# A change to a kernel

A Trainium2 kernel in raw Bass. Each change is traced through the code before it is run; then its result is given, and at the end why.

## The inputs

The reference program's inputs, by name, type and shape:

~~~text
L0_attn_x: float32 [8, 512, 256]
L0_attn_w_dq: float32 [192, 256]
L0_attn_w_uq: float32 [256, 192]
L0_attn_w_dkv: float32 [64, 256]
L0_attn_w_uk: float32 [256, 64]
L0_attn_w_uv: float32 [256, 64]
L0_attn_w_qr: float32 [1024, 192]
L0_attn_w_kr: float32 [1024, 256]
L0_attn_w_out: float32 [256, 256]
L0_ffn_gate_weight: float32 [32, 256]
L0_ffn_gate_up_proj: float32 [32, 192, 256]
L0_ffn_down_proj: float32 [32, 256, 96]
L0_ffn_merge_groups: int32 [32]
L0_ffn_dominant_experts: int32 [8]
L0_c: float32 [8, 256]
L0_wmod: float32 [256, 1536]
~~~

## The kernel

This version passes the check below. Parts that the changes do not touch are left out, as marked.

~~~python
from contextlib import ExitStack
import numpy as np
import concourse.bass as bass
from concourse import mybir
ALU = mybir.AluOpType
ACT = mybir.ActivationFunctionType
AX_X = mybir.AxisListType.X
F32 = mybir.dt.float32
F32R = mybir.dt.float32r
BF16 = mybir.dt.bfloat16
I32 = mybir.dt.int32
P = 128
B, S, E = 8, 512, 256
H, HD, RD = 16, 16, 64
HALF = RD // 2
CQ, CKV = 192, 64
HG = 4
NG = H // HG
DK = RD + HD
TT = S // P
EC = E // P
SCALE = float(1.0 / np.sqrt(DK))
EPS = 1e-5
NX, TOPK, G, FI = 32, 8, 8, 96
FT = G * FI // P
NROPE = 2 * P
NQ = NG * NROPE + H * HD
MASKED = -1.0e30
PT_N = [S - j * P for j in range(TT)]
PT_OFF = [sum(HG * n for n in PT_N[:j]) for j in range(TT)]
PT_COLS = sum(HG * n for n in PT_N)
ST_JOBS = [(0, 0, 1), (0, 1, 1), (0, 2, 1), (0, 3, 1), (1, 0, 1), (1, 1, 1), (1, 2, 1), (1, 3, 1),
           (2, 0, 2), (2, 2, 2), (3, 0, 4)]
NST = len(ST_JOBS)
MAX_JOBS = []
for _h in (0, 2):
    MAX_JOBS += [[(_h, 3)], [(_h, 0), (_h, 2)], [(_h + 1, 3)], [(_h + 1, 0), (_h + 1, 2)], [(_h, 1), (_h + 1, 1)]]
NMAX = len(MAX_JOBS)
MAX_FROM = 4
FULL_RING, PROB_RING, OT_BANKS = 4, 2, 2
FUSE = [(c, at, min(512, NQ - at)) for c in range(EC) for at in range(0, NQ, 512)]
def project_steps(ahead, g, between=()):
    out = [("rope", ahead, g, 0), *between, ("rope", ahead, g, 1)]
    if g % 2 == 0:
        out.append(("content", ahead, g))
    return out + [("heads", ahead, g)]
def attend_steps(g, maxima):
    out, at = [], 0
    for n in range(NST):
        out.append(("score", 0, g, n))
        if n in (7, 9, 10):
            out.append(("value", 0, g, ST_JOBS[n][0] - 1))
        if n >= MAX_FROM:
            take = (len(maxima) * (n - MAX_FROM + 1)) // (NST - MAX_FROM)
            out += maxima[at:take]
            at = take
    return out + [("value", 0, g, TT - 1)]
def all_maxima(ahead, g):
    return [("maxima", ahead, g, i) for i in range(NMAX)]
def setup_steps():
    out = [("stats1", 0), ("mod",), ("gates",), ("norm1", 0), ("turn1", 0, 0), ("turn1", 0, 1)]
    out += [("fuse", i) for i in range(len(FUSE))]
    out += [("latent", 0)] + project_steps(0, 0) + [("values", 0, 0), ("values", 0, 1)]
    return out + all_maxima(0, 0) + project_steps(0, 1) + [("shift", 0, 0), ("split_ffn",)]
def body_steps(last):
    def next_batch(*steps):
        return [] if last else list(steps)
    out = [("loads", 0)] + next_batch(("load_next", 1)) + attend_steps(0, all_maxima(0, 1))
    out += project_steps(0, 2, [("shift", 0, 1)]) + [("attn_out", 0, 0)]
    out += next_batch(("stats1", 1)) + attend_steps(1, all_maxima(0, 2))
    out += project_steps(0, 3, [("shift", 0, 2)]) + [("attn_out", 0, 1)]
    out += next_batch(("norm1", 1)) + attend_steps(2, all_maxima(0, 3)) + [("attn_out", 0, 2)]
    out += next_batch(("turn1", 1, 0), ("turn1", 1, 1)) + [("shift", 0, 3)]
    out += next_batch(("latent", 1), *project_steps(1, 0))
    out += attend_steps(3, next_batch(*all_maxima(1, 0))) + [("attn_out", 0, 3)]
    out += next_batch(("values", 1, 0), ("values", 1, 1), ("rope", 1, 1, 0))
    out += [("mix", 0, 0), ("mix", 0, 1), ("stats2", 0), ("norm2", 0)]
    out += next_batch(("shift", 1, 0), ("rope", 1, 1, 1), ("heads", 1, 1))
    out += [("turn2", 0, 0), ("turn2", 0, 1), ("logits", 0, 0), ("logits", 0, 1), ("top", 0)]
    out += [("gate", 0, 0), ("up", 0, 0), ("gate", 0, 1), ("up", 0, 1), ("turn_w", 0)]
    for k in range(2, FT):
        out += [("weigh", 0, k - 2), ("gate", 0, k), ("up", 0, k)]
    return out + [("weigh", 0, FT - 2), ("weigh", 0, FT - 1), ("down", 0, 0), ("down", 0, 1), ("store", 0)]
def banks_of(step):
    kind = step[0]
    if kind in ("rope", "content"):
        return 2
    return int(kind in ("mod", "gates", "turn1", "turn2", "fuse", "latent", "values", "maxima", "shift", "mix",
                        "logits", "gate", "up", "turn_w", "weigh", "down"))
def ring_places(steps):
    place, n = {}, 0
    for s in steps:
        for i in range(banks_of(s)):
            place[(*s, i) if banks_of(s) > 1 else s] = n
            n += 1
    return place, n
SETUP, FIRST, LAST = setup_steps(), body_steps(False), body_steps(True)
PLACES = {}
for _name, _steps in (("setup", SETUP), ("body", FIRST), ("last", LAST)):
    PLACES[_name] = ring_places(_steps)
NSETUP, NBODY = PLACES["setup"][1], PLACES["body"][1]
assert NBODY % FULL_RING == 0
class Count:
    def __init__(self, sem, per, by=1):
        self.sem, self.per, self.by = sem, per, by
    def at(self, b, ahead, k):
        return b * (self.per * self.by) + (ahead * self.per + k + 1) * self.by
def block_program(nc, x, wu_t, w_dq, wk_t, wdkv_t, wuk_t, wuv_t, wo_p, gw_t, gup_t, dn_t, groups, chosen,
                  c_t, wmod, cos_t, sin_t, out):
    gates_dram = nc.dram_tensor("gates_scratch", [B, 2 * E], F32, kind="Internal").ap()
    ctx = ExitStack()
    with ctx:
        def sb(name, shape, dt=F32):
            return ctx.enter_context(nc.sbuf_tensor(name, shape, dt))
        def sem(name):
            return ctx.enter_context(nc.semaphore(name))
        wq_hi, wq_lo = sb("wq_hi", [P, EC, NQ], F32R), sb("wq_lo", [P, EC, NQ], F32R)
        wk_hi, wk_lo = sb("wk_hi", [P, EC, NG * NROPE], F32R), sb("wk_lo", [P, EC, NG * NROPE], F32R)
        wd_hi, wd_lo = sb("wd_hi", [P, EC, CKV], F32R), sb("wd_lo", [P, EC, CKV], F32R)
        gu_hi, gu_lo = sb("gu_hi", [P, EC, 2 * G * FI], F32R), sb("gu_lo", [P, EC, 2 * G * FI], F32R)
        gw_hi, gw_lo = sb("gw_hi", [P, EC, NX], F32R), sb("gw_lo", [P, EC, NX], F32R)
# ... lines 122 to 131 left out
        xn = sb("xn", [P, TT, E])
        xr = sb("xr", [P, TT, E])
        hf = sb("hf", [P, EC, S])
# ... lines 135 to 138 left out
        rot = sb("rot", [P, 2, 4, S])
        con = sb("con", [P, 2, S])
        qh = sb("qh", [P, 2, HG, S], F32R)
        kh = sb("kh", [P, 2, HG, S], F32R)
        pt = sb("pt", [P, PT_COLS])
        act = pt[:, 0:FT * S].rearrange("p (k s) -> p k s", k=FT)
        on = sb("on", [P, NG, S])
        small = sb("small", [P, 256])
        norm_bc, norm_r = hf[:, 0, :], hf[:, 1, :]
        sum2 = hf[:, 0, :].rearrange("p (t e) -> p t e", t=2)
        th = on[:, 0:2, :]
        wT = sb("wT", [2 * NX, S], F32R)
        mcol = sb("mcol", [P, 2, HG * TT])
        nm = sb("nm", [HG * TT, 2, P])
        stat, mv = small[:, 0:24].rearrange("p (t k) -> p t k", t=TT), small[:, 24:32].rearrange("p (t k) -> p t k", t=TT)
# ... lines 154 to 161 left out
        gid = small[0:2 * NX, 100:101]
        idx_sb = sb("idx_sb", [1, G], I32)
        grp_i = sb("grp_i", [2 * NX, 1], I32)
        gclamp = on[0:B, 2:4, :]
        wmod_st = pt[:, 0:EC * 6 * E].rearrange("p (c n) -> p c n", c=EC)
        wk_st = pt[:, EC * 6 * E:EC * 6 * E + 2 * NG * NROPE].rearrange("p (c n) -> p c n", c=EC)
        gu_st = pt[:, 0:EC * 2 * G * FI].rearrange("p (c n) -> p c n", c=EC)
        rot_flat = rot[:, :, :, :].rearrange("p a b s -> p (a b s)")
        wu_st = rot_flat[:, 0:2 * NQ].rearrange("p (c n) -> p c n", c=2)
        wdq_st = rot_flat[:, 2 * NQ:2 * NQ + 2 * E].rearrange("p (c n) -> p c n", c=2)
        wd_st = rot_flat[:, 3200:3200 + EC * CKV].rearrange("p (c n) -> p c n", c=EC)
        gw_st = rot_flat[:, 3400:3400 + EC * NX].rearrange("p (c n) -> p c n", c=EC)
        gnum = on[:, :, :].rearrange("p a s -> p (a s)")[:, 0:G * FI]
        full = [ctx.enter_context(nc.psum_tensor(f"full{i}", [P, 512], F32)) for i in range(FULL_RING)]
        prob = [ctx.enter_context(nc.psum_tensor(f"prob{i}", [P, 512], F32)) for i in range(PROB_RING)]
        ot = [ctx.enter_context(nc.psum_tensor(f"ot{i}", [P, 512], F32)) for i in range(OT_BANKS)]
# ... lines 178 to 182 left out
        gates_stored = sem("gates_stored")
        stored = Count(sem("stored"), 1, 16)
        NHD = 6
        heads_loaded = [Count(sem(f"heads_loaded{i}"), NG // 2, 16 * NHD) for i in range(2)]
        shift_loaded = [Count(sem(f"shift_loaded{i}"), NG // 2, 16 * HG) for i in range(2)]
        full_sem, prob_sem = sem("full_filled"), sem("prob_filled")
        prob_filled = Count(prob_sem, NG * NST)
        value_added = Count(sem("value_added"), NG * TT)
        stats_read = [Count(sem(f"stats{i}_read"), 1) for i in (1, 2)]
# ... lines 192 to 195 left out
        lo_ready = [Count(sem(f"h{i}_lo_ready"), EC) for i in (1, 2)]
# ... lines 197 to 200 left out
        attn_ready = Count(sem("attn_ready"), NG)
        mix_gated = Count(sem("mix_gated"), 2)
        mix_added = Count(sem("mix_added"), 2)
# ... lines 204 to 215 left out
        inner_ready = Count(sem("inner_ready"), FT)
        down_gated = Count(sem("down_gated"), 2)
        down_added = Count(sem("down_added"), 2)
        dve_setup = sem("dve_setup")
        keys_split, key_ones = sem("keys_split"), sem("key_ones")
# ... lines 221 to 235 left out
        def full_value(b, part, place):
            if part == "setup":
                return place + 1
            return b * NBODY + (NSETUP + place + 1)
        def bank(part, place):
            return full[(place if part == "setup" else NSETUP + place) % FULL_RING]
        def wait_full(e, b, part, step):
            place = PLACES[part][0][step]
            e.wait_ge(full_sem, full_value(b, part, place))
            return bank(part, place)
        def wait(e, count, b, ahead, k):
            v = count.at(b, ahead, k)
            if not isinstance(v, int) or v > 0:
                e.wait_ge(count.sem, v)
        def wait_alone(e, count, b, ahead, k):
            wait(e, count, b, ahead, k)
            e.sem_inc(waits_passed, 1)
# ... lines 253 to 271 left out
        ORDER = {part: sorted(PLACES[part][0], key=PLACES[part][0].get) for part in PLACES}
        SETUP_READ = {("mod",): 2, ("gates",): 4, **{("fuse", i): 6 + i for i in range(6)}}
        def take_bank(e, b, part, step):
            place = PLACES[part][0][step]
            back = place - FULL_RING
            if back >= 0:
                prev, shift = ORDER[part][back], 0
            elif part == "setup":
                prev = None
            elif isinstance(b, int) and b == 0:
                prev, shift = ORDER["setup"][back], 0
            else:
                prev, shift = ORDER["body"][back], -1
            if prev is not None:
                if prev in SETUP_READ:
                    e.wait_ge(dve_setup, SETUP_READ[prev])
                else:
                    count, ahead, k = reader(prev)
                    wait(e, count, b, ahead + shift, k)
            return bank(part, place)
        def parts(program):
            def run(e):
                program(e, 0, "setup", SETUP)
                program(e, 0, "body", FIRST)
                with e.Fori(1, B - 1) as b:
                    program(e, b, "body", FIRST)
                program(e, B - 1, "last", LAST)
            return run
        def head_value(b, ahead, g):
            ahead, g = ahead + g // NG, g % NG
            return g % 2, ahead, g // 2
        def wait_parity(e, counts, b, ahead, g):
            par, ahead, k = head_value(b, ahead, g)
            wait(e, counts[par], b, ahead, k)
        block = ctx.enter_context(nc.Block())
        @block.sync
        def _(sp):
            def x_rows(b, ahead):
                return x[bass.ds(b + ahead, 1), :, :].rearrange("o (t p) e -> p (o t) e", p=P)
# ... lines 311 to 327 left out
            sp.dma_start(idx_sb[:, :], chosen).then_inc(ld_idx, 16)
            sp.wait_ge(ld_idx, 16)
            sp.wait_ge(dve_setup, 4)
            for g in range(G):
                xp = sp.value_load(idx_sb[0:1, g:g + 1], min_val=0, max_val=NX - 1)
                src = gup_t[bass.ds(xp, 1), :, :].rearrange("o (c p) n -> p (o c) n", p=P)
                for half in range(2):
                    at = half * G * FI + g * FI
                    sp.dma_start(gu_st[:, :, at:at + FI], src[:, :, half * FI:(half + 1) * FI]).then_inc(ld_ffn, 16)
                for r in range(0, FI, 32):
                    row = g * FI + r
                    sp.dma_start(dn[row % P:row % P + 32, row // P, :],
                                 dn_t[bass.ds(xp, 1), r:r + 32, :].rearrange("o r e -> (o r) e")).then_inc(ld_ffn, 16)
            sp.dma_start(gates_dram, gclamp[:, 0, :]).then_inc(gates_stored, 16)
            sp.wait_ge(gates_stored, 16)
            sp.wait_ge(key_ones, 1)
            def program(sp, b, part, steps):
                for step in steps:
                    kind, ahead = step[0], step[1] if len(step) > 1 else 0
                    if kind == "heads":
                        g = step[2]
                        par, head_ahead, k = head_value(b, ahead, g)
                        wait_alone(sp, prob_filled, b, ahead, (g - 2) * NST + NST - 1)
                        for t, dst in ((0, kh), (1, qh)):
                            wait_alone(sp, rope_ready, b, ahead, 2 * g + t)
                            wait_alone(sp, con_ready, b, ahead, 2 * (g // 2) + t)
                            for half, slot in ((0, 0), (1, 3)):
                                sp.dma_start(dst[half * HALF:(half + 1) * HALF, par, :, :].bitcast(F32),
                                             rot[:, t, slot, :]).then_inc(heads_loaded[par].sem, 16)
                            row = (g % 2) * HG * HD
                            sp.dma_start(dst[RD:DK, par, :, :].bitcast(F32), con[row:row + HG * HD, t, :])\
                              .then_inc(heads_loaded[par].sem, 16)
                    elif kind == "shift":
                        g = step[2]
                        wait_alone(sp, nm_ready, b, ahead, g)
                        for h in range(HG):
                            sp.dma_start(qh[DK:DK + 1, g % 2, h, :].bitcast(F32).rearrange("o (q t) -> o q t", q=TT),
                                         nm[h * TT:(h + 1) * TT, g % 2, :]).then_inc(shift_loaded[g % 2].sem, 16)
                    elif kind == "loads":
                        wait_alone(sp, stored, b, ahead - 1, 0)
                        wait_alone(sp, down_gated, b, ahead - 1, 1)
                        sp.dma_start(xr[:, :, :], x_rows(b, ahead)).then_inc(res_loaded.sem, 16)
                        sp.dma_start(gate_bc[:, :], gates_dram[bass.ds(b + ahead, 1), :].broadcast_to([P, 2 * E]))\
                          .then_inc(gate_loaded.sem, 16)
                    elif kind == "load_next":
                        if isinstance(b, int) and b == 0:
                            sp.wait_ge(full_sem, full_value(0, "setup", PLACES["setup"][0][("turn1", 0, 1)]))
                        else:
                            sp.wait_ge(full_sem, full_value(b, "body", PLACES["body"][0][("turn2", 0, 1)] - NBODY))
                            sp.sem_inc(waits_passed, 1)
                        sp.dma_start(xn[:, :, :], x_rows(b, ahead)).then_inc(x_loaded.sem, 16)
                    elif kind == "store":
                        wait_alone(sp, down_added, b, ahead, 1)
                        sp.dma_start(out[bass.ds(b + ahead, 1), :, :].rearrange("o (t p) e -> p (o t) e", p=P),
                                     xr[:, :, :]).then_inc(stored.sem, 16)
# ... lines 383 to 385 left out
        def _(pool):
            pool.memset(ident[:, :], 0.0).then_inc(pool_setup, 1)
            pool.memset(mask_qk[:, :], 0.0).then_inc(pool_setup, 1)
            pool.memset(mask_kq[:, :], 0.0).then_inc(pool_setup, 1)
            pool.memset(half_neg[:, :], -0.5)
            pool.memset(vals[:, :, :, :], 1.0)
            pool.wait_ge(pool_setup, 3)
            pool.affine_select(out=ident[:, :], in_=ident[:, :], compare_op=ALU.not_equal, fill=1.0, base=0,
                               pattern=[[-1, P]], channel_multiplier=1).then_inc(pool_setup, 1)
            pool.affine_select(out=mask_qk[:, :], in_=mask_qk[:, :], compare_op=ALU.is_ge, fill=MASKED, base=0,
                               pattern=[[-1, P]], channel_multiplier=1)
            pool.affine_select(out=mask_kq[:, :], in_=mask_kq[:, :], compare_op=ALU.is_ge, fill=MASKED, base=0,
                               pattern=[[1, P]], channel_multiplier=-1)
            pool.iota(gnum.rearrange("p (g i) -> p g i", g=G), pattern=[[1, G], [0, FI]], base=0,
                      channel_multiplier=0, allow_small_or_imprecise_dtypes=True).then_inc(pool_setup, 1)
            pool.wait_ge(pool_setup, 5)
            pool.tensor_copy(ident_b[:, :], ident[:, :]).then_inc(consts_ready, 1)
            def program(pool, b, part, steps):
                for step in steps:
                    kind, ahead = step[0], step[1] if len(step) > 1 else 0
                    if kind in ("norm1", "norm2"):
                        i = int(kind[-1]) - 1
                        wait(pool, var_ready[i], b, ahead, 0)
                        pool.tensor_tensor(rstd, veps, half_neg[:, :], ALU.pow).then_inc(rstd_ready[i].sem, 1)
                    elif kind == "rope":
                        g, t = step[2:]
                        wait(pool, rotated, b, ahead, 2 * g + t)
                        pool.tensor_tensor(rot[:, t, 0, :], rot[:, t, 0, :], rot[:, t, 2, :], ALU.subtract)
                        pool.tensor_tensor(rot[:, t, 3, :], rot[:, t, 3, :], rot[:, t, 1, :], ALU.add)\
                            .then_inc(rope_ready.sem, 1)
            parts(program)(pool)
        @block.scalar
        def _(sc):
# ... lines 419 to 425 left out
            def program(sc, b, part, steps):
                for step in steps:
# ... lines 428 to 433 left out
                    elif kind == "split_ffn":
                        sc.wait_ge(ld_ffn, 16 * 5 * G)
                        for k in range(EC):
                            sc.activation(gu_hi[:, k, :], gu_st[:, k, :], ACT.Copy).then_inc(act_setup, 1)
                        sc.wait_ge(dve_setup, 13)
                    elif kind in ("turn1", "turn2"):
                        i, c = int(kind[-1]) - 1, step[2]
                        if kind == "turn1" and part == "setup" and c == 0:
                            sc.wait_ge(dve_setup, 3)
                        if i == 0:
                            wait(sc, lo_ready[1], b, ahead - 2, c)
                            wait(sc, attn_ready, b, ahead - 1, NG - 2)
                        else:
                            wait(sc, lo_ready[0], b, ahead + 1 if part == "body" else ahead, c)
                            wait(sc, attn_ready, b, ahead, NG - 1)
                        ps = wait_full(sc, b, part, step)
                        sc.activation(hf[:, c, :], ps[:, :], ACT.Identity,
                                      scale=modT[:, 4 * i + 2 + c, bass.ds(b + ahead, 1)],
                                      bias=modT[:, 4 * i + c, bass.ds(b + ahead, 1)]).then_inc(turned[i].sem, 1)
                    elif kind == "latent":
                        wait(sc, vals_ready, b, ahead - 1, 1)
                        ps = wait_full(sc, b, part, step)
                        sc.activation(ckv[:, :], ps[0:CKV, :], ACT.Copy).then_inc(latent_ready.sem, 1)
                    elif kind == "values":
                        i = step[2]
# ... lines 459 to 471 left out
                    elif kind == "shift":
                        g = step[2]
                        par, back, k = head_value(b, ahead - 1, g - 2 + NG)
                        wait(sc, shift_loaded[par], b, back, k)
                        ps = wait_full(sc, b, part, step)
                        sc.activation(nm[:, g % 2, :], ps[0:HG * TT, 0:P], ACT.Copy, scale=-1.0)\
                          .then_inc(nm_ready.sem, 1)
                    elif kind == "score":
                        g, n = step[2:]
                        j, h0, nh = ST_JOBS[n]
                        at, cols = PT_OFF[j] + h0 * PT_N[j], nh * PT_N[j]
                        wait(sc, value_added, b, ahead, (g - 1) * TT + j)
                        wait(sc, prob_filled, b, ahead, g * NST + n)
                        sc.activation(pt[:, at:at + cols], prob[(g * NST + n) % PROB_RING][:, 0:cols], ACT.Exp,
                                      scale=SCALE).then_inc(exp_ready.sem, 1)
# ... lines 487 to 500 left out
        def _(ve):
            chained = [0]
            def chain(instruction):
                chained[0] += 1
                instruction.then_inc(setup_chain, 1)
                ve.wait_ge(setup_chain, chained[0])
            ve.memset(kh[64:96, :, :, :].bitcast(F32), 1.0).then_inc(key_ones, 1)
            ve.wait_ge(act_setup, 1)
            chain(ve.scalar_tensor_tensor(scT[:, :, :], scT[:, :, :], 1.0, ct[:, :, :], ALU.add, ALU.mult))
            ve.tensor_scalar(scT[:, :, :], scT[:, :, :], 0.5, None, ALU.mult).then_inc(dve_setup, 1)
            ve.wait_ge(act_setup, 5)
            ve.tensor_tensor(wd_lo[:, :, :], wd_st, wd_hi[:, :, :], ALU.subtract)
            for k in range(EC):
                ve.tensor_tensor(wk_lo[:, k, :], wk_st[:, k, :], wk_hi[:, k, :], ALU.subtract)
            ve.tensor_tensor(gw_lo[:, :, :], gw_st, gw_hi[:, :, :], ALU.subtract).then_inc(keys_split, 1)
            def program(ve, b, part, steps):
                for step in steps:
# ... lines 518 to 540 left out
                    elif kind == "fuse":
# ... lines 542 to 545 left out
                        ve.tensor_tensor(wq_lo[:, ec, c0:c0 + n], ps[:, 0:n], wq_hi[:, ec, c0:c0 + n],
                                         ALU.subtract).then_inc(dve_setup, 1)
                    elif kind == "split_ffn":
                        for k in range(EC):
                            ve.wait_ge(act_setup, 12 + k)
                            ve.tensor_tensor(gu_lo[:, k, :], gu_st[:, k, :], gu_hi[:, k, :], ALU.subtract)\
                              .then_inc(dve_setup, 1)
                    elif kind in ("stats1", "stats2"):
                        i = int(kind[-1]) - 1
                        src = xr if i else xn
                        if i:
                            wait_alone(ve, mix_added, b, ahead, 1)
                        else:
                            wait_alone(ve, x_loaded, b, ahead, 0)
                        for t in range(TT):
                            last = ve.bn_stats(stat[:, t, :], src[:, t, :])
                        last.then_inc(stats_read[i].sem, 1)
                        wait_alone(ve, stats_read[i], b, ahead, 0)
                        for t in range(TT):
                            last = ve.bn_aggr(mv[:, t, :], stat[:, t, :])
                        last.then_inc(aggregated[i].sem, 1)
                        wait(ve, aggregated[i], b, ahead, 0)
                        ve.tensor_scalar(veps, mv[:, :, 1], EPS, None, ALU.add).then_inc(var_ready[i].sem, 1)
                    elif kind in ("norm1", "norm2"):
                        i = int(kind[-1]) - 1
# ... lines 571 to 576 left out
                    elif kind in ("turn1", "turn2"):
                        i, c = int(kind[-1]) - 1, step[2]
                        hi, lo = ((h1_hi, h1_lo), (h2_hi, h2_lo))[i]
                        wait(ve, turned[i], b, ahead, c)
                        ve.tensor_copy(hi[:, c, :], hf[:, c, :]).then_inc(hi_ready[i].sem, 1)
                        wait(ve, hi_ready[i], b, ahead, c)
                        ve.tensor_tensor(lo[:, c, :], hf[:, c, :], hi[:, c, :], ALU.subtract)\
                          .then_inc(lo_ready[i].sem, 1)
                    elif kind == "rope":
                        g, t = step[2:]
                        if part == "setup" and t == 0:
                            ve.wait_ge(ld_tab, 32)
                        wait_parity(ve, heads_loaded, b, ahead - 1, g - 1 + NG)
                        first = wait_full(ve, b, part, (*step, 0))
                        ve.tensor_tensor(rot[:, t, 0, :], first[:, :], cos_sb[:, :], ALU.mult)
                        ve.tensor_tensor(rot[:, t, 1, :], first[:, :], sin_sb[:, :], ALU.mult)
                        second = wait_full(ve, b, part, (*step, 1))
                        ve.tensor_tensor(rot[:, t, 2, :], second[:, :], sin_sb[:, :], ALU.mult)
                        ve.tensor_tensor(rot[:, t, 3, :], second[:, :], cos_sb[:, :], ALU.mult)\
                          .then_inc(rotated.sem, 1)
# ... lines 597 to 622 left out
                    elif kind == "mix":
# ... lines 624 to 631 left out
                        wait(ve, mix_gated, b, ahead, i)
                        ve.tensor_tensor(xr[:, 2 * i:2 * i + 2, :], xr[:, 2 * i:2 * i + 2, :], sum2[:, :, :], ALU.add)\
                          .then_inc(mix_added.sem, 1)
                        wait(ve, mix_added, b, ahead, i)
                    elif kind == "logits":
                        i = step[2]
                        ps = wait_full(ve, b, part, step)
# ... lines 639 to 686 left out
                    elif kind == "down":
# ... lines 688 to 693 left out
                        ve.tensor_tensor(xr[:, 2 * i:2 * i + 2, :], xr[:, 2 * i:2 * i + 2, :], sum2[:, :, :], ALU.add)\
                          .then_inc(down_added.sem, 1)
                        wait(ve, down_added, b, ahead, i)
            parts(program)(ve)
        @block.tensor
        def _(pe):
            def three(ps, whi, wlo, xhi, xlo):
                for c in range(EC):
                    pe.matmul(ps, wlo(c), xhi(c), start=c == 0, stop=False)
                    pe.matmul(ps, whi(c), xlo(c), start=False, stop=False)
                    last = pe.matmul(ps, whi(c), xhi(c), start=False, stop=c == EC - 1)
                return last
            def columns(hi, lo, c0, n):
                return (lambda c: hi[:, c, c0:c0 + n]), (lambda c: lo[:, c, c0:c0 + n])
            rows1 = (lambda c: h1_hi[:, c, :]), (lambda c: h1_lo[:, c, :])
            rows2 = (lambda c: h2_hi[:, c, :]), (lambda c: h2_lo[:, c, :])
            def program(pe, b, part, steps):
                for step in steps:
# ... lines 712 to 740 left out
                    elif kind in ("turn1", "turn2"):
# ... lines 742 to 746 left out
                        for t in range(TT):
                            last = pe.transpose(ps[:, t * P:(t + 1) * P], xn[:, t, c * P:(c + 1) * P], ident[:, :])
                        last.then_inc(full_sem, 1)
                    elif kind == "latent":
                        if part == "setup":
                            pe.wait_ge(keys_split, 1)
                            pe.wait_ge(ld_small, 16 * 5)
                        wait(pe, lo_ready[0], b, ahead, EC - 1)
                        ps = take_bank(pe, b, part, step)
                        three(ps[0:CKV, :], *columns(wd_hi, wd_lo, 0, CKV), *rows1).then_inc(full_sem, 1)
                    elif kind == "rope":
                        g, t = step[2:]
                        hi, lo = ((wk_hi, wk_lo), (wq_hi, wq_lo))[t]
                        if part == "setup" and t == 1:
                            pe.wait_ge(dve_setup, 11)
                        for half in range(2):
                            ps = take_bank(pe, b, part, (*step, half))
# ... lines 764 to 800 left out
                    elif kind == "score":
# ... lines 802 to 808 left out
                        wait(pe, exp_ready, b, ahead, g * NST + n - PROB_RING)
                        for i in range(nh):
                            h, at = h0 + i, i * PT_N[j]
                            pe.matmul(ps[:, at:at + PT_N[j]], kh[0:DK + 1, par, h, j * P:(j + 1) * P].bitcast(F32),
                                      qh[0:DK + 1, par, h, j * P:S].bitcast(F32), start=True, stop=False)
                            last = pe.matmul(ps[:, at:at + P], ident_b[:, :], mask_kq[:, :], start=False, stop=True)
                        last.then_inc(prob_sem, 1)
                    elif kind == "value":
                        g, j = step[2:]
                        if j == 0:
                            wait(pe, vals_ready, b, ahead, 1)
                            wait(pe, attn_ready, b, ahead, g - OT_BANKS)
                        jobs = [n for n in range(NST) if ST_JOBS[n][0] == j]
                        wait(pe, exp_ready, b, ahead, g * NST + jobs[-1])
                        o = ot[g % OT_BANKS]
                        for h in range(HG):
                            at = PT_OFF[j] + h * PT_N[j]
                            last = pe.matmul(o[32 * h:32 * h + 32, j * P:S], vals[:, j, HG * g + h, :],
                                             pt[:, at:at + PT_N[j]], start=j == 0, stop=j == TT - 1)
                        last.then_inc(value_added.sem, 1)
                    elif kind == "mix":
                        i = step[2]
                        wait(pe, attn_ready, b, ahead, NG - 1)
                        ps = take_bank(pe, b, part, step)
                        for t in range(2):
                            tok = (2 * i + t) * P
                            for g in range(NG):
                                last = pe.matmul(ps[:, t * E:(t + 1) * E], on[:, g, tok:tok + P], wo[:, g, :],
                                                 start=g == 0, stop=g == NG - 1)
                        last.then_inc(full_sem, 1)
                    elif kind == "logits":
                        i = step[2]
                        wait(pe, lo_ready[1], b, ahead, EC - 1)
                        ps = take_bank(pe, b, part, step)
                        for t in range(2):
                            tok = (2 * i + t) * P
                            last = three(ps[:, t * NX:(t + 1) * NX],
                                         lambda c: h2_hi[:, c, tok:tok + P], lambda c: h2_lo[:, c, tok:tok + P],
                                         lambda c: gw_hi[:, c, :], lambda c: gw_lo[:, c, :])
                        last.then_inc(full_sem, 1)
                    elif kind in ("gate", "up"):
                        k = step[2]
                        if isinstance(b, int) and b == 0 and kind == "gate" and k == 0:
                            pe.wait_ge(dve_setup, 13)
                        ps = take_bank(pe, b, part, step)
                        at = (kind == "up") * G * FI + k * P
# ... lines 855 to 861 left out
                    elif kind == "weigh":
# ... lines 863 to 865 left out
                        pe.matmul(ps[:, :], spread[:, k * P:(k + 1) * P], wT[:, :], start=True, stop=True)\
                          .then_inc(full_sem, 1)
                    elif kind == "down":
                        i = step[2]
                        wait(pe, inner_ready, b, ahead, FT - 1)
                        ps = take_bank(pe, b, part, step)
                        for t in range(2):
                            tok = (2 * i + t) * P
                            for k in range(FT):
                                last = pe.matmul(ps[:, t * E:(t + 1) * E], act[:, k, tok:tok + P], dn[:, k, :],
                                                 start=k == 0, stop=k == FT - 1)
                        last.then_inc(full_sem, 1)
            parts(program)(pe)
_OUT = (B, S, E)
def kernel(L0_attn_x, L0_attn_w_dq, L0_attn_w_uq, L0_attn_w_dkv, L0_attn_w_uk, L0_attn_w_uv, L0_attn_w_qr,
# ... lines 881 to 884 left out
    def rope_rows(w):
        w = np.asarray(w)
        return w.reshape(NG, HG, 2, HALF, w.shape[1]).transpose(0, 2, 3, 1, 4).reshape(NG * NROPE, w.shape[1])
    def content_rows(w):
        w = np.asarray(w)
        return w.reshape(NG, HG, HD, w.shape[1]).transpose(0, 2, 1, 3).reshape(H * HD, w.shape[1])
# ... lines 891 to 914 left out
    for name, a in data.items():
        a = np.ascontiguousarray(a)
        arrays[f"{name}_dram"] = a
        args.append(nc.dram_tensor(f"{name}_dram", a.shape, mybir.dt.from_np(a.dtype), kind="ExternalInput").ap())
    out = nc.dram_tensor("out_dram", _OUT, F32, kind="ExternalOutput").ap()
# ... lines 920 to 923 left out
~~~

## The check

Each version is built for the chip and then run in the instruction-level simulator with its race detector on. The run must end, and the outputs must be finite and agree with the reference within bounds. A version can fail by a data race, a semaphore race, a deadlock, NaN or inf, wrong values, a read of memory that it has not written, or a refusal by the build. The simulator fills memory that was never written with NaN and refuses most reads of bytes that still belong to an earlier tile. The race detector takes semaphore waits and drains, with what follows from them, as order. Queue order serves between TensorE's matmuls and transposes, except in the row-tile case below; on another engine it does not order a compute instruction's write after an earlier compute instruction's read, whatever the distance. It also counts as data races, when nothing orders them, two engines on one PSUM bank and 32-partition quadrant, reads included; two matmuls from different row tiles of one tiling mode into one bank and quadrant; and two Pool instructions in which different Q7 cores both read or both write the same 16 partitions, the cores being counted from each operand's start partition. A wait on an engine's compute instruction covers its earlier compute instructions. Most reads of SBUF or PSUM bytes last written under another tensor's name are refused, padding included.

## Change 1, to the kernel above

~~~diff
--- before.py
+++ after.py
@@ -27,8 +27,8 @@
 NQ = NG * NROPE + H * HD
 MASKED = -1.0e30
 PT_N = [S - j * P for j in range(TT)]
-PT_OFF = [sum(HG * n for n in PT_N[:j]) for j in range(TT)]
-PT_COLS = sum(HG * n for n in PT_N)
+PT_OFF = [(j % 2) * HG * PT_N[0] for j in range(TT)]
+PT_COLS = HG * (PT_N[0] + PT_N[1])
 ST_JOBS = [(0, 0, 1), (0, 1, 1), (0, 2, 1), (0, 3, 1), (1, 0, 1), (1, 1, 1), (1, 2, 1), (1, 3, 1),
            (2, 0, 2), (2, 2, 2), (3, 0, 4)]
 NST = len(ST_JOBS)
@@ -36,11 +36,11 @@
 for _h in (0, 2):
     MAX_JOBS += [[(_h, 3)], [(_h, 0), (_h, 2)], [(_h + 1, 3)], [(_h + 1, 0), (_h + 1, 2)], [(_h, 1), (_h + 1, 1)]]
 NMAX = len(MAX_JOBS)
-MAX_FROM = 4
+MAX_FROM = 5
 FULL_RING, PROB_RING, OT_BANKS = 4, 2, 2
 FUSE = [(c, at, min(512, NQ - at)) for c in range(EC) for at in range(0, NQ, 512)]
 def project_steps(ahead, g, between=()):
-    out = [("rope", ahead, g, 0), *between, ("rope", ahead, g, 1)]
+    out = [("rope", ahead, g, 0), ("rotate", ahead, g, 0), *between, ("rope", ahead, g, 1), ("rotate", ahead, g, 1)]
     if g % 2 == 0:
         out.append(("content", ahead, g))
     return out + [("heads", ahead, g)]
@@ -69,18 +69,19 @@
     out += project_steps(0, 2, [("shift", 0, 1)]) + [("attn_out", 0, 0)]
     out += next_batch(("stats1", 1)) + attend_steps(1, all_maxima(0, 2))
     out += project_steps(0, 3, [("shift", 0, 2)]) + [("attn_out", 0, 1)]
-    out += next_batch(("norm1", 1)) + attend_steps(2, all_maxima(0, 3)) + [("attn_out", 0, 2)]
+    out += next_batch(("norm1", 1)) + attend_steps(2, all_maxima(0, 3))
     out += next_batch(("turn1", 1, 0), ("turn1", 1, 1)) + [("shift", 0, 3)]
-    out += next_batch(("latent", 1), *project_steps(1, 0))
+    out += next_batch(("latent", 1), *project_steps(1, 0)) + [("attn_out", 0, 2)]
     out += attend_steps(3, next_batch(*all_maxima(1, 0))) + [("attn_out", 0, 3)]
-    out += next_batch(("values", 1, 0), ("values", 1, 1), ("rope", 1, 1, 0))
+    out += next_batch(("values", 1, 0), ("values", 1, 1), ("rope", 1, 1, 0), ("rotate", 1, 1, 0))
     out += [("mix", 0, 0), ("mix", 0, 1), ("stats2", 0), ("norm2", 0)]
-    out += next_batch(("shift", 1, 0), ("rope", 1, 1, 1), ("heads", 1, 1))
-    out += [("turn2", 0, 0), ("turn2", 0, 1), ("logits", 0, 0), ("logits", 0, 1), ("top", 0)]
-    out += [("gate", 0, 0), ("up", 0, 0), ("gate", 0, 1), ("up", 0, 1), ("turn_w", 0)]
-    for k in range(2, FT):
-        out += [("weigh", 0, k - 2), ("gate", 0, k), ("up", 0, k)]
-    return out + [("weigh", 0, FT - 2), ("weigh", 0, FT - 1), ("down", 0, 0), ("down", 0, 1), ("store", 0)]
+    out += next_batch(("shift", 1, 0), ("rope", 1, 1, 1))
+    out += [("turn2", 0, 0), ("turn2", 0, 1)] + next_batch(("rotate", 1, 1, 1), ("heads", 1, 1))
+    out += [("logits", 0, 0), ("logits", 0, 1), ("top", 0)]
+    out += [("gate", 0, 0), ("up", 0, 0), ("gate", 0, 1), ("up", 0, 1), ("turn_w", 0), ("gate", 0, 2), ("up", 0, 2)]
+    for k in range(3, FT):
+        out += [("weigh", 0, k - 3), ("gate", 0, k), ("up", 0, k)]
+    return out + [("weigh", 0, k) for k in range(FT - 3, FT)] + [("down", 0, 0), ("down", 0, 1), ("store", 0)]
 def banks_of(step):
     kind = step[0]
     if kind in ("rope", "content"):
@@ -144,7 +145,7 @@
         act = pt[:, 0:FT * S].rearrange("p (k s) -> p k s", k=FT)
         on = sb("on", [P, NG, S])
         small = sb("small", [P, 256])
-        norm_bc, norm_r = hf[:, 0, :], hf[:, 1, :]
+        norm_bc, norm_r = sb("norm_bc", [P, S])[:, :], sb("norm_r", [P, S])[:, :]
         sum2 = hf[:, 0, :].rearrange("p (t e) -> p t e", t=2)
         th = on[:, 0:2, :]
         wT = sb("wT", [2 * NX, S], F32R)
@@ -162,16 +163,16 @@
         gid = small[0:2 * NX, 100:101]
         idx_sb = sb("idx_sb", [1, G], I32)
         grp_i = sb("grp_i", [2 * NX, 1], I32)
-        gclamp = on[0:B, 2:4, :]
+        gclamp = rot[0:B, 1, 2:4, :]
         wmod_st = pt[:, 0:EC * 6 * E].rearrange("p (c n) -> p c n", c=EC)
-        wk_st = pt[:, EC * 6 * E:EC * 6 * E + 2 * NG * NROPE].rearrange("p (c n) -> p c n", c=EC)
+        wk_st = on[:, :, :].rearrange("p g s -> p (g s)").rearrange("p (c n) -> p c n", c=EC)
         gu_st = pt[:, 0:EC * 2 * G * FI].rearrange("p (c n) -> p c n", c=EC)
         rot_flat = rot[:, :, :, :].rearrange("p a b s -> p (a b s)")
         wu_st = rot_flat[:, 0:2 * NQ].rearrange("p (c n) -> p c n", c=2)
         wdq_st = rot_flat[:, 2 * NQ:2 * NQ + 2 * E].rearrange("p (c n) -> p c n", c=2)
         wd_st = rot_flat[:, 3200:3200 + EC * CKV].rearrange("p (c n) -> p c n", c=EC)
         gw_st = rot_flat[:, 3400:3400 + EC * NX].rearrange("p (c n) -> p c n", c=EC)
-        gnum = on[:, :, :].rearrange("p a s -> p (a s)")[:, 0:G * FI]
+        gnum = hf[:, :, :].rearrange("p a s -> p (a s)")[:, 0:G * FI]
         full = [ctx.enter_context(nc.psum_tensor(f"full{i}", [P, 512], F32)) for i in range(FULL_RING)]
         prob = [ctx.enter_context(nc.psum_tensor(f"prob{i}", [P, 512], F32)) for i in range(PROB_RING)]
         ot = [ctx.enter_context(nc.psum_tensor(f"ot{i}", [P, 512], F32)) for i in range(OT_BANKS)]
@@ -407,7 +408,7 @@
                         i = int(kind[-1]) - 1
                         wait(pool, var_ready[i], b, ahead, 0)
                         pool.tensor_tensor(rstd, veps, half_neg[:, :], ALU.pow).then_inc(rstd_ready[i].sem, 1)
-                    elif kind == "rope":
+                    elif kind == "rotate":
                         g, t = step[2:]
                         wait(pool, rotated, b, ahead, 2 * g + t)
                         pool.tensor_tensor(rot[:, t, 0, :], rot[:, t, 0, :], rot[:, t, 2, :], ALU.subtract)
@@ -441,11 +442,9 @@
                         if kind == "turn1" and part == "setup" and c == 0:
                             sc.wait_ge(dve_setup, 3)
                         if i == 0:
-                            wait(sc, lo_ready[1], b, ahead - 2, c)
-                            wait(sc, attn_ready, b, ahead - 1, NG - 2)
+                            wait(sc, down_added, b, ahead - 2, 1)
                         else:
-                            wait(sc, lo_ready[0], b, ahead + 1 if part == "body" else ahead, c)
-                            wait(sc, attn_ready, b, ahead, NG - 1)
+                            wait(sc, mix_added, b, ahead, 1)
                         ps = wait_full(sc, b, part, step)
                         sc.activation(hf[:, c, :], ps[:, :], ACT.Identity,
                                       scale=modT[:, 4 * i + 2 + c, bass.ds(b + ahead, 1)],
@@ -480,7 +479,7 @@
                         g, n = step[2:]
                         j, h0, nh = ST_JOBS[n]
                         at, cols = PT_OFF[j] + h0 * PT_N[j], nh * PT_N[j]
-                        wait(sc, value_added, b, ahead, (g - 1) * TT + j)
+                        wait(sc, value_added, b, ahead, g * TT + j - 2)
                         wait(sc, prob_filled, b, ahead, g * NST + n)
                         sc.activation(pt[:, at:at + cols], prob[(g * NST + n) % PROB_RING][:, 0:cols], ACT.Exp,
                                       scale=SCALE).then_inc(exp_ready.sem, 1)
@@ -504,7 +503,8 @@
                 chained[0] += 1
                 instruction.then_inc(setup_chain, 1)
                 ve.wait_ge(setup_chain, chained[0])
-            ve.memset(kh[64:96, :, :, :].bitcast(F32), 1.0).then_inc(key_ones, 1)
+            ve.memset(kh[64:P, :, :, :].bitcast(F32), 1.0)
+            ve.memset(qh[64:P, :, :, :].bitcast(F32), 0.0).then_inc(key_ones, 1)
             ve.wait_ge(act_setup, 1)
             chain(ve.scalar_tensor_tensor(scT[:, :, :], scT[:, :, :], 1.0, ct[:, :, :], ALU.add, ALU.mult))
             ve.tensor_scalar(scT[:, :, :], scT[:, :, :], 0.5, None, ALU.mult).then_inc(dve_setup, 1)
@@ -552,14 +552,11 @@
                               .then_inc(dve_setup, 1)
                     elif kind in ("stats1", "stats2"):
                         i = int(kind[-1]) - 1
-                        src = xr if i else xn
-                        if i:
-                            wait_alone(ve, mix_added, b, ahead, 1)
-                        else:
+                        if i == 0:
                             wait_alone(ve, x_loaded, b, ahead, 0)
-                        for t in range(TT):
-                            last = ve.bn_stats(stat[:, t, :], src[:, t, :])
-                        last.then_inc(stats_read[i].sem, 1)
+                            for t in range(TT):
+                                last = ve.bn_stats(stat[:, t, :], xn[:, t, :])
+                            last.then_inc(stats_read[i].sem, 1)
                         wait_alone(ve, stats_read[i], b, ahead, 0)
                         for t in range(TT):
                             last = ve.bn_aggr(mv[:, t, :], stat[:, t, :])
@@ -582,15 +579,15 @@
                         wait(ve, hi_ready[i], b, ahead, c)
                         ve.tensor_tensor(lo[:, c, :], hf[:, c, :], hi[:, c, :], ALU.subtract)\
                           .then_inc(lo_ready[i].sem, 1)
-                    elif kind == "rope":
+                    elif kind == "rotate":
                         g, t = step[2:]
                         if part == "setup" and t == 0:
                             ve.wait_ge(ld_tab, 32)
                         wait_parity(ve, heads_loaded, b, ahead - 1, g - 1 + NG)
-                        first = wait_full(ve, b, part, (*step, 0))
+                        first = wait_full(ve, b, part, ("rope", *step[1:], 0))
                         ve.tensor_tensor(rot[:, t, 0, :], first[:, :], cos_sb[:, :], ALU.mult)
                         ve.tensor_tensor(rot[:, t, 1, :], first[:, :], sin_sb[:, :], ALU.mult)
-                        second = wait_full(ve, b, part, (*step, 1))
+                        second = wait_full(ve, b, part, ("rope", *step[1:], 1))
                         ve.tensor_tensor(rot[:, t, 2, :], second[:, :], sin_sb[:, :], ALU.mult)
                         ve.tensor_tensor(rot[:, t, 3, :], second[:, :], cos_sb[:, :], ALU.mult)\
                           .then_inc(rotated.sem, 1)
@@ -632,7 +629,11 @@
                         wait(ve, mix_gated, b, ahead, i)
                         ve.tensor_tensor(xr[:, 2 * i:2 * i + 2, :], xr[:, 2 * i:2 * i + 2, :], sum2[:, :, :], ALU.add)\
                           .then_inc(mix_added.sem, 1)
-                        wait(ve, mix_added, b, ahead, i)
+                        wait_alone(ve, mix_added, b, ahead, i)
+                        for t in (2 * i, 2 * i + 1):
+                            last = ve.bn_stats(stat[:, t, :], xr[:, t, :])
+                        if i == 1:
+                            last.then_inc(stats_read[1].sem, 1)
                     elif kind == "logits":
                         i = step[2]
                         ps = wait_full(ve, b, part, step)
@@ -697,8 +698,9 @@
             parts(program)(ve)
         @block.tensor
         def _(pe):
-            def three(ps, whi, wlo, xhi, xlo):
+            def three(ps, whi, wlo, xhi, xlo, ready=lambda c: None):
                 for c in range(EC):
+                    ready(c)
                     pe.matmul(ps, wlo(c), xhi(c), start=c == 0, stop=False)
                     pe.matmul(ps, whi(c), xlo(c), start=False, stop=False)
                     last = pe.matmul(ps, whi(c), xhi(c), start=False, stop=c == EC - 1)
@@ -751,9 +753,9 @@
                         if part == "setup":
                             pe.wait_ge(keys_split, 1)
                             pe.wait_ge(ld_small, 16 * 5)
-                        wait(pe, lo_ready[0], b, ahead, EC - 1)
-                        ps = take_bank(pe, b, part, step)
-                        three(ps[0:CKV, :], *columns(wd_hi, wd_lo, 0, CKV), *rows1).then_inc(full_sem, 1)
+                        ps = take_bank(pe, b, part, step)
+                        three(ps[0:CKV, :], *columns(wd_hi, wd_lo, 0, CKV), *rows1,
+                              ready=lambda c: wait(pe, lo_ready[0], b, ahead, c)).then_inc(full_sem, 1)
                     elif kind == "rope":
                         g, t = step[2:]
                         hi, lo = ((wk_hi, wk_lo), (wq_hi, wq_lo))[t]
@@ -809,8 +811,8 @@
                         wait(pe, exp_ready, b, ahead, g * NST + n - PROB_RING)
                         for i in range(nh):
                             h, at = h0 + i, i * PT_N[j]
-                            pe.matmul(ps[:, at:at + PT_N[j]], kh[0:DK + 1, par, h, j * P:(j + 1) * P].bitcast(F32),
-                                      qh[0:DK + 1, par, h, j * P:S].bitcast(F32), start=True, stop=False)
+                            pe.matmul(ps[:, at:at + PT_N[j]], kh[:, par, h, j * P:(j + 1) * P].bitcast(F32),
+                                      qh[:, par, h, j * P:S].bitcast(F32), start=True, stop=False)
                             last = pe.matmul(ps[:, at:at + P], ident_b[:, :], mask_kq[:, :], start=False, stop=True)
                         last.then_inc(prob_sem, 1)
                     elif kind == "value":
@@ -828,23 +830,24 @@
                         last.then_inc(value_added.sem, 1)
                     elif kind == "mix":
                         i = step[2]
-                        wait(pe, attn_ready, b, ahead, NG - 1)
                         ps = take_bank(pe, b, part, step)
                         for t in range(2):
                             tok = (2 * i + t) * P
                             for g in range(NG):
+                                if i == 0 and t == 0:
+                                    wait(pe, attn_ready, b, ahead, g)
                                 last = pe.matmul(ps[:, t * E:(t + 1) * E], on[:, g, tok:tok + P], wo[:, g, :],
                                                  start=g == 0, stop=g == NG - 1)
                         last.then_inc(full_sem, 1)
                     elif kind == "logits":
                         i = step[2]
-                        wait(pe, lo_ready[1], b, ahead, EC - 1)
                         ps = take_bank(pe, b, part, step)
                         for t in range(2):
                             tok = (2 * i + t) * P
                             last = three(ps[:, t * NX:(t + 1) * NX],
                                          lambda c: h2_hi[:, c, tok:tok + P], lambda c: h2_lo[:, c, tok:tok + P],
-                                         lambda c: gw_hi[:, c, :], lambda c: gw_lo[:, c, :])
+                                         lambda c: gw_hi[:, c, :], lambda c: gw_lo[:, c, :],
+                                         ready=lambda c: wait(pe, lo_ready[1], b, ahead, c))
                         last.then_inc(full_sem, 1)
                     elif kind in ("gate", "up"):
                         k = step[2]
@@ -867,11 +870,12 @@
                           .then_inc(full_sem, 1)
                     elif kind == "down":
                         i = step[2]
-                        wait(pe, inner_ready, b, ahead, FT - 1)
                         ps = take_bank(pe, b, part, step)
                         for t in range(2):
                             tok = (2 * i + t) * P
                             for k in range(FT):
+                                if i == 0 and t == 0:
+                                    wait(pe, inner_ready, b, ahead, k)
                                 last = pe.matmul(ps[:, t * E:(t + 1) * E], act[:, k, tok:tok + P], dn[:, k, :],
                                                  start=k == 0, stop=k == FT - 1)
                         last.then_inc(full_sem, 1)
~~~

### Trace

1. The diff in order.
 - `PT_OFF`/`PT_COLS`: `pt` becomes two alternating regions of 3584 columns in all, from 5120.
 - `MAX_FROM` 5: placement of maxima.
 - Steps: `rotate` is split from `rope`; `attn_out 2`, the last `heads` and `weigh` move.
 - `norm_bc`, `norm_r`: own tensors instead of `hf`.
 - `gclamp`: from `on` to `rot[0:B, 1, 2:4, :]`. `wk_st`: from `pt` to `on`. `gnum`: from `on` to `hf`.
 - Pool and Vector handle `rotate`. Scalar `turn1`/`turn2` waits change to `down_added`/`mix_added`. The Exp wait becomes `g * TT + j - 2`.
 - `kh` and `qh` rows 64 to 127 get memsets; the score matmul takes 128 rows.
 - `bn_stats` of `xr` moves into `mix`.
 - TensorE waits of `latent`, `logits`, `mix` and `down` become per slice.

2. Does everything still fit in `pt`? `PT_N` = 512, 384, 256, 128; offsets are 0, 2048, 0, 2048; the size is 4*(512+384) = 3584. `act` takes 6*512 = 3072, `wmod_st` 2*1536 = 3072, `gu_st` 3072. All fit. `wk_st` takes 2*1024 = 2048, exactly `on`. `gnum` takes 768 of the 1024 columns of `hf`. SBUF shrinks by 6 KiB in `pt` and grows by 4 KiB for the norms.

3. Can an Exp overwrite probabilities still being read? For j=0 of g the wait index is 4g-2, value (g-1, 2), the last reader of region 0. For j=1 it is 4g-1, value (g-1, 3). For j=2 it is 4g, value (g, 0); for j=3 it is 4g+1, value (g, 1). Each names the last reader. Deadlock? Value 0 is issued after score 7, value 1 after score 9 and value 2 after score 10. Exp 8 needs value 0, whose Exps are 0 to 3. Score 10 needs Exp 8, already satisfiable; Exp 10 needs value 1, issued after score 9. No cycle. Across a batch, Exp 0 waits `prob_filled`, which covers the earlier `down` reads of `act`.

4. Does the split `rotate` block the ring? In the body the order is rope(1,1,1) with two banks, turn2 with two banks, then `logits`, whose first bank is four places back and is read by the rotate. Vector does turn2 first, which needs the transposes and ScalarE, then the rotate. TensorE issued both transposes before `logits`, so all proceed. The step kinds that take banks keep their counts, and NBODY is unchanged. The hidden `reader` is keyed on the same rope step and counts rotations in order.

5. `hf` reuse. `turn1` with ahead 1 waits `down_added` at 2b, the previous batch's last `sum2` read. Vector's earlier lo reads lie before it, and a wait covers them. `turn2` waits `mix_added` of this batch, the last `sum2` read, and Vector's turn1 reads are earlier too. For `gnum`, ScalarE waits `dve_setup` 3 before the first write to `hf`; the Vector reader of `gnum` is in left-out lines and is not guessed at.

6. Scores at 128 rows. Row 80 of `kh` is 1.0 and of `qh` is the shift; rows 81 to 127 are 1.0 and 0.0, adding zero. `key_ones` rides on the second memset, covers the first, and SP waits for it before any `heads` DMA. The start partition 64 with 64 partitions is fine.

7. Statistics. `mix` waits `mix_added` before `bn_stats` of the same rows; `stats_read[1]` rises on the last one and covers both iterations. `stat` was last read by the earlier `bn_aggr`, covered by the `aggregated` wait. Closed.

8. Per-slice waits. `latent` and `logits` wait `lo_ready` c before slice c, and lo was issued after hi. `mix` waits `attn_ready` g before `on[:, g]` in its first pass; `down` waits `inner_ready` k likewise. Later passes follow those waits.

9. `gclamp` in `rot`. The flat offset is (1*4+2)*512 = 3072, so `gclamp[:, 0, :]` is columns 3072 to 3583 on partitions 0 to 7. `wu_st` ends at 2560 and `wdq_st` at 3072. `wd_st` (3200 to 3327) and `gw_st` (3400 to 3463) lie inside it. Their Vector reads end with `keys_split`, before the program's `gates`. ScalarE's copies are ordered by `ve.wait_ge(act_setup, 5)`. A Vector self-wait separates `gw_lo` from the `gclamp` write, the one on `stats_read[0]` in the setup's `stats1`; TensorE's `keys_split` wait comes only at `latent`.

10. Who reads `gclamp` last, and who overwrites it? SP issues `sp.dma_start(gates_dram, gclamp[:, 0, :]).then_inc(gates_stored, 16)` after `wait_ge(dve_setup, 4)` and 40 expert DMAs. The source is now `rot[0:8, 1, 2, :]`. The first `rotate` with t=1, in setup, has Vector execute `ve.tensor_tensor(rot[:, t, 2, :], second[:, :], sin_sb[:, :], ALU.mult)` over the same bytes.

11. Does anything make that rotate wait for the store?
 - `wait_parity(ve, heads_loaded, b, ahead - 1, g - 1 + NG)`: for b=0, ahead=0, g=0, `head_value(0, -1, 3)` gives parity 1, ahead -1, k 1. The value is (-2+1+1)*96 = 0, so `wait` emits nothing.
 - `ld_tab` covers only table loads, and only at t=0.
 - `wait_full` follows TensorE's rope(0,0,1). TensorE there waits `dve_setup` 11, raised by Vector's own fuses, plus banks. None follows `gates_stored`.
 - SP is the only printed waiter on `gates_stored`. Its first program DMA is `heads` for g=0, which itself waits `rope_ready` for t=1, downstream of the rotate.
 - ScalarE's `ld_ffn` wait counts the expert DMAs only, and comes at `split_ffn`, after the rotate.

12. Could the expert DMAs' place on the SP queue help? No: the store is behind them, and nothing makes Vector wait for SP. The Trainium skill's page "DMA: Bandwidth & Descriptors" gives the completion semaphore as the ordering a kernel author has, and no such wait reaches Vector. Before the change the source was `on[0:8, 2]`, first overwritten by attention output after the heads, which SP issues only after `gates_stored` reached 16. The move to `rot` loses that path. Vector's left-out parts before this rotate (mod, gates, fuse, norm) had no printed need for this semaphore.

13. Weighing. Ring, probability regions and row padding close. The unordered pair is the gates store reading `rot[0:8, 1, 2, :]` and Vector's setup rotate writing it. It exists on every schedule, occurs in setup before any output, and the detector reports it whether or not the values survive. If the write wins, gates would also be wrong, but later. The forecast is a data race; the residue is a wait in a left-out line.

Verdict before the run: it fails with a data race (chance of passing: 13 in 100).

### Result

The version failed with a data race.

~~~text
RaceCondition: Single-core race (core 0)
WRITE(rot) without proper synchronization with prior op READ(rot) that updates gates_stored to 16, but this WRITE only waited on gates_stored >= 0. The prior op is SDMA packets on HWDGE queue of SP (qSPDynamicHW) engines 0,1,2,3,4,5,6,7 (#58 on engine 0).
Prior Instruction I-344 :  SP DMACopy out=[dt.float32@gates_scratch_set:[[512, 8], [1, 512]]] in=[dt.float32@rot_set+3072:[[4096, 8], [1, 512]]] queue=qSPDynamicHW mode=Copy oob_is_err=True cce_op=AluOpType.bypass single_packet=False ant_dge_precooked=True  update:S[gates_stored]+=16
Current Instruction I-1780 : DVE TensorTensor wait:S[full_filled]>=15 out=[dt.float32@rot_set+3072:[[4096, 128], [1, 512]]] in=[dt.float32@full2_set:[[512, 128], [1, 512]], dt.float32@sin_sb_set:[[512, 128], [1, 512]]] op=AluOpType.mult 
~~~

## Trying a fix

Steps 10 and 11 found this fault: I-344 is SP's gates store reading `rot` at 3072, and I-1780 is Vector's setup product into slot 2, with `gates_stored` waited only to 0. Vector must wait for 16 before that write; `on` now holds `wk_st`.

~~~diff
--- before.py
+++ after.py
@@ -584,4 +584,5 @@
                         if part == "setup" and t == 0:
                             ve.wait_ge(ld_tab, 32)
+                            ve.wait_ge(gates_stored, 16)
                         wait_parity(ve, heads_loaded, b, ahead - 1, g - 1 + NG)
                         first = wait_full(ve, b, part, ("rope", *step[1:], 0))
~~~

The first setup rotation now follows the store's full completion, and the t=1 rotation follows on the same engine. No deadlock arises: SP needs `ld_idx` and `dve_setup` 4 before the store, both raised without any rotation, and `gates_stored` rises only once. The remaining risk is a fault hidden behind the first, most likely in the delayed weighing or the moved `attn_out`, whose buffers rest partly on left-out lines. Chance of passing: 77 in 100.

The patched version passed the check.

The run confirms the patch in the simulator only; it was not run on a chip. The fault is cured with slightly more order than needed: the wait stands at t=0, whose rotation writes only `rot[:, 0, ...]`, so that rotation can no longer overlap the store. The first write to the stored bytes comes at t=1, where the wait would suffice. The doubts about weighing and `attn_out` rested partly on left-out lines; no such fault showed.

## Why change 1 failed

The deciding rule, from the message and from the Trainium skill's "DMA: Bandwidth & Descriptors": a compute engine's later write of a DMA's source must be ordered after that DMA's completion, as by a wait, directly or through a chain, for its completion semaphore.

With `gclamp` in `on`, the later attention output was likely protected through SP's `sp.wait_ge(gates_stored, 16)` ahead of every `heads` DMA; the writing lines are left out. A chip has the same hazard: a late store would carry rotated values into the gates. How often it loses there is not run.

The trace in hindsight. The forecast of the trace was right. Steps 10 and 11 decided it; step 9 supplied the address.

One detail is false. Step 11 says SP's "first program DMA is `heads` for g=0, which itself waits `rope_ready` for t=1"; the first DMAs fill `kh` at t=0 and wait for the t=0 count and `con_ready`, the t=1 wait coming after them. The conclusion stands, since this rotate waits for no `heads` DMA.

Step 9's order of `gw_lo` and the `gclamp` write rests on the printed `stats1` wait; step 5's doubt about the `gnum` reader and step 12's account of attention output rest on left-out lines. The message settles one pair only. The patched version passed without touching the other two orders, so the check found no race there.

To carry over. When a staging view that a DMA reads moves to another buffer, find the first later writer of the new bytes on each engine and check that it waits, directly or through a chain, for that DMA's completion semaphore; the old buffer's chain may not reach it.
